# A change to a kernel

A Trainium2 kernel in raw Bass for eight cores. Each change is traced through the code before it is run; then its result is given, and at the end why.

## The inputs

The reference program's inputs, by name, type and shape, before any split over the cores:

~~~text
L0_attn_x: float32 [4, 1024, 256]
L0_attn_Wq: float32 [256, 256]
L0_attn_bq: float32 [256]
L0_attn_Wk: float32 [256, 256]
L0_attn_bk: float32 [256]
L0_attn_Wv: float32 [256, 256]
L0_attn_bv: float32 [256]
L0_attn_W1: float32 [256, 256]
L0_attn_b1: float32 [256]
L0_attn_W2: float32 [1024, 256]
L0_attn_b2: float32 [1024]
L0_attn_W3: float32 [256, 1024]
L0_attn_b3: float32 [256]
L0_ffn_Wq: float32 [256, 256]
L0_ffn_Wk: float32 [256, 256]
L0_ffn_Wv: float32 [256, 256]
L0_ffn_Wo: float32 [256, 256]
L0_ffn_g1: float32 [256]
L0_ffn_b1: float32 [256]
L0_ffn_g2: float32 [256]
L0_ffn_b2: float32 [256]
L0_ffn_Wg: float32 [256, 8]
L0_ffn_W1: float32 [8, 256, 128]
L0_ffn_W2: float32 [8, 128, 256]
~~~

## The kernel

This version passes the check below. Parts that the changes do not touch are left out, as marked.

~~~python
import math
from contextlib import ExitStack
import concourse.bass as bass
from concourse import mybir
ACT = mybir.ActivationFunctionType
ALU = mybir.AluOpType
AX = mybir.AxisListType
F32 = mybir.dt.float32
F32R = mybir.dt.float32r
BF16 = mybir.dt.bfloat16
U32 = mybir.dt.uint32
CORES = 8
P = 128
NB, S, D = 4, 1024, 256
HID = 1024
NH, DK = 16, 16
# ... lines 17 to 19 left out
HALF = 512
C = S // HALF
TH = T // C
# ... lines 23 to 28 left out
SHIFT_ROWS = 2
ROWS = 64
RING = 10
SLOTS = 4
VW = 32
QUARTER = HALF // 4
class LayerNorm:
# ... lines 36 to 67 left out
    def wait_roots(self, eng, g):
        eng.wait_ge(self.rstd_ready, g + 1)
# ... lines 70 to 76 left out
def build(nc, a, out):
    with ExitStack() as ctx:
# ... lines 79 to 98 left out
        def semaphore(name):
            return nc.alloc_semaphore(name)
        ident = sb("ident", [P, P])
# ... lines 102 to 136 left out
        w1_rows, bias_line, ones_line, *h1T, queries1, vh, o_out = region(
            [("w1_rows", [P, K, D], F32), ("bias_line", [1, 4 * D], F32), ("ones_line", [1, P], F32)], [(f"h1T_{n}", [P, K, HALF], F32R) for n in ("hi", "lo")],
                                         [("queries1", [P, NPOS, HALF], F32R), ("vh", [P, 2, T, VW], F32),
                                          ("o_out", [P, 2, QUARTER], F32)])
# ... lines 141 to 150 left out
        col = {n: columns[:, K * (u + 1) + M2:K * (u + 2) + M2] for u, n in enumerate(("g1", "b1", "g2", "b2"))}
        squares = sb("squares", [P, 2, D])
        negated = flat(squares)[0:SHIFT_ROWS * TH, 0:2 * P].bitcast(F32R).rearrange("r (u p) -> r u p", u=2)
# ... lines 154 to 158 left out
        banks = ctx.enter_context(nc.psum_tensor("banks", [P, 8, HALF], F32))
        X, Y = 0, 4
        maxima = sb("maxima", [P, 2, TH])
        shift_parts = sb("shift_parts", [P, 2, SHIFT_ROWS * TH], F32R)
# ... lines 163 to 177 left out
        loaded = {n: semaphore(f"{n}_loaded") for n in weights if n != "WqkT"}
        wqk_loaded = [semaphore(f"wqk_loaded{k}") for k in range(K)]
        turn = {n: i for i, n in enumerate(loaded)}
        first_hi_cut, first_cut = semaphore("wqk_hi_cut"), semaphore("wqk_cut")
        hi_cut, later_cut = (semaphore(f"weights_{n}") for n in ("hi_cut", "later_cut"))
        def load_weights(eng, n):
            eng.dma_start(weights[n][2][:, :, :], a[n].rearrange("(k p) n -> p k n", p=P))\
                .then_inc(loaded[n], 16)
        def cut_weights_hi(act, n):
            hi, lo, raw = weights[n]
            act.wait_ge(loaded[n], 16)
            act.activation(hi[:, :, :], raw[:, :, :], ACT.Copy).then_inc(hi_cut, 1)
        def cut_weights_lo(eng, n):
            hi, lo, raw = weights[n]
            eng.wait_ge(hi_cut, turn[n] + 1)
            eng.tensor_tensor(lo[:, :, :], raw[:, :, :], hi[:, :, :].bitcast(F32), ALU.subtract)\
                .then_inc(later_cut, 1)
        def wait_weights(pe, n):
            pe.wait_ge(later_cut, turn[n] + 1)
        ident_zeroed, ident_ready = semaphore("ident_zeroed"), semaphore("ident_ready")
        consts, ones_set = semaphore("consts_loaded"), semaphore("v_ones_set")
        rows_loaded, rows_spread, rows_copied = (semaphore(f"bias_rows_{n}") for n in ("loaded", "spread", "copied"))
        halves = [range(TH * c, TH * c + TH) for c in range(C)]
        pairs = [range(n, n + 2) for n in range(0, T, 2)]
        own_pairs, PAIRS = pairs[:TH // 2], T // 2
        ln_in = LayerNorm(sb, nc, "ln_in", mhalf, pairs)
        ln_out = LayerNorm(sb, nc, "ln_out", mhalf, pairs)
        ln_z = LayerNorm(sb, nc, "ln_z", mhalf, pairs, once=len(own_pairs), twice=PAIRS)
        ln_m = LayerNorm(sb, nc, "ln_m", mhalf, own_pairs)
        ln_o = LayerNorm(sb, nc, "ln_o", mhalf, [range(t, t + 1) for t in range(TH)])
        x_loaded = [semaphore(f"x_loaded{g}") for g in range(PAIRS)]
        x_normed = semaphore("x_normed")
        xT_ready, xT_hi, xT_lo = (semaphore(f"xT_{n}") for n in ("ready", "hi", "lo"))
        qk_ready, qk_biased = semaphore("qk_ready"), semaphore("qk_biased")
        squared, floored, rnorm_ready = semaphore("squared"), semaphore("floored"), semaphore("rnorm_ready")
        q_scaled = semaphore("q_scaled")
        v_ready, v_hi, v_lo = semaphore("v_ready"), semaphore("v_hi"), semaphore("v_lo")
        fold_ready, fold_hi, fold_lo = semaphore("fold_ready"), semaphore("fold_hi"), semaphore("fold_lo")
        w1_rows_loaded, moved = semaphore("w1_rows_loaded"), semaphore("b1_moved_steps")
        qkT_ready, qkT_hi, qkT_lo = (semaphore(f"qkT_{n}") for n in ("ready", "hi", "lo"))
        tile_ready, f32_done = semaphore("tile_ready"), semaphore("f32_done")
        hi_done, lo_done = semaphore("hi_done"), semaphore("lo_done")
        o_ready, den_inverted, o_done = semaphore("o_ready"), semaphore("den_inverted"), semaphore("o_done")
        h3_ready, h3_biased, h3_normed = semaphore("h3_ready"), semaphore("h3_biased"), semaphore("h3_normed")
        x1_done = semaphore("x1_done")
        prepared, rows_zeroed = semaphore("buffers_prepared"), semaphore("last_rows_zeroed")
        wo_last_loaded, last_ready = semaphore("wo_last_loaded"), semaphore("last_heads_ready")
        wo_added, last_added = semaphore("wo_added"), semaphore("last_heads_added")
        last_scaled, last_part_added = semaphore("last_head_scaled"), semaphore("last_head_part_added")
        a_normed, z_done = semaphore("a_normed"), semaphore("z_done")
        unit_hi, rest_done, again_done = semaphore("unit_hi"), semaphore("rest_done"), semaphore("unit_again")
        unit_ready = semaphore("unit_ready")
        av_ready, av_copied, vh_ready = semaphore("av_ready"), semaphore("av_copied"), semaphore("vh_ready")
        q_loaded = [semaphore(f"q_loaded{n}") for n in range(SLOTS)]
        k_loaded = [semaphore(f"k_loaded{n}") for n in range(SLOTS)]
# ... lines 233 to 239 stand in the diff
        aoT_ready = semaphore("aoT_ready")
        aoT_hi, aoT_lo = semaphore("aoT_hi"), semaphore("aoT_lo")
        wo_ready, m_normed = semaphore("wo_ready"), semaphore("m_normed")
        xfT_ready, xf_done, xf_hi, xf_lo = (semaphore(f"xf_{n}") for n in ("ready", "done", "hi", "lo"))
        gate_ready, choose, gap_exp_done = semaphore("gate_ready"), semaphore("choose"), semaphore("gap_exp_done")
        up_ready, up_hi, up_lo = semaphore("up_ready"), semaphore("up_hi"), semaphore("up_lo")
        down_ready, y_summed, y_normed = semaphore("down_ready"), semaphore("y_summed"), semaphore("y_normed")
        part_scaled, part_added = semaphore("part_scaled"), semaphore("part_added")
        out_done, out_stored = semaphore("out_done"), semaphore("out_stored")
        CUT_P = [0, T]
        CUT_H1 = [2 * T, 2 * T + K + M2]
        CUT_H2 = [2 * T + K, 2 * T + 2 * K + M2]
        CUT_A = 2 * (T + K + M2)
        def bank_of(n):
            if n < 2 * T:
                return X + n % 4
            for c in range(C):
                if CUT_H1[c] <= n < CUT_H1[c] + K:
                    return Y + n - CUT_H1[c]
            return Y + (n - CUT_H2[0]) % 4 if n < CUT_H1[1] else X + (n - CUT_H2[1]) % 4
        AX_BANK = (X, Y + 2)
        UNITS = ((1, 0, 0, 2), (1, 1, 0, 3), (0, 0, 0, 0), (0, 1, 0, 1), (1, 0, 1, 2), (1, 1, 1, 3))
        EARLY_UNITS = 4
        AV_BANK = (4, 5, 0, 1)
        AGAIN_AT = (1, 2)
        def unit_block(n, at):
            which, m, c, _ = UNITS[n]
            return key_blocks[c][:, NPOS * m + at, :] if which else query_blocks[m][:, at, :]
        ST, ST_BANKS, PV = 4, 3, 7
        DIRECT = 2
        WO_BANK, LAST_BANK = 2, ((1, 6, 2, 0), (5, 3, 1, 6))
        GATE_BANK, UP_BANK, DOWN_BANK, FINAL_BANK = 6, (7, 0, 1), (2, 4), (7, 0, 1, 4)
# ... lines 272 to 301 stand in the diff
            return slice(ROWS * g, ROWS * g + many)
        xb = a["x"].rearrange("(t p) d -> p t d", p=P)
        outb = out.rearrange("(t p) d -> p t d", p=P)
        block = ctx.enter_context(nc.Block())
        @block.sync
        def _(sp):
            def load_keys(j, c):
                m, row, to = j // (NH // K), DK * (j % (NH // K)), ROWS * c
                sp.dma_start(k_stack[to:to + STACK, j % SLOTS, :].bitcast(F32),
                             key_blocks[c][row:row + DK, NPOS * m:NPOS * m + NPOS, :].bitcast(F32))\
                    .then_inc(k_loaded[j % SLOTS], 16)
            def load_queries(j):
                m, row = j // (NH // K), DK * (j % (NH // K))
                for g in range(2):
                    sp.dma_start(q_stack[ROWS * g:ROWS * g + STACK, j % SLOTS, :].bitcast(F32),
                                 query_blocks[m][row:row + DK, :, :].bitcast(F32)).then_inc(q_loaded[j % SLOTS], 16)
            def load_shift(j):
                sp.wait_ge(negated_done, j + 1)
                for g in range(2):
                    row = ROWS * g + STACK
                    sp.dma_start(q_stack[row:row + SHIFT_ROWS, j % SLOTS, :].bitcast(F32), negated[:, j % 2, :].bitcast(F32))\
                        .then_inc(shift_loaded[j % SLOTS], 16)
            def load_rows(g):
                two = slice(pairs[g].start, pairs[g].stop)
                sp.dma_start(x_in[:, two, :], xb[:, two, :]).then_inc(x_loaded[g], 16)
            load_rows(0)
            load_rows(1)
            for k in range(K):
                sp.dma_start(wqk_raw[:, k, :], a["WqkT"][P * k:P * k + P, :]).then_inc(wqk_loaded[k], 16)
            load_rows(2)
            load_rows(3)
            load_weights(sp, "Wv")
            load_weights(sp, "W1T")
            sp.dma_start(columns[:, :], a["columns"]).then_inc(consts, 16)
# ... lines 336 to 364 left out
            for j in range(NH):
                if j == NH - SLOTS + 1:
                    for u in range(TH):
                        sp.dma_start(wo_last[VW * u:VW * u + DK, :, 0:D],
                                     a["Uo"][D - DIRECT * DK:D, :].rearrange("(n r) d -> r n d", n=DIRECT))\
                            .then_inc(wo_last_loaded, 16)
                if j + 1 < NH:
                    load_shift(j + 1)
                if j + SLOTS < NH:
# ... lines 374 to 382 left out
        def _(pool):
            pool.memset(mhalf[:, :], -0.5).then_inc(ident_zeroed, 1)
            pool.memset(ident[:, :], 0.0).then_inc(ident_zeroed, 1)
            pool.wait_ge(ident_zeroed, 2)
            pool.affine_select(out=ident[:, :], in_=ident[:, :], compare_op=ALU.not_equal, fill=1.0, base=0,
                               pattern=[[-1, P]], channel_multiplier=1).then_inc(ident_ready, 1)
            pool.memset(ones_line[:, :], 1.0).then_inc(ident_ready, 1)
            for g in range(PAIRS):
                ln_in.roots(pool, g)
            for part, value in zip(v, (1.0, 0.0)):
                pool.memset(part[:, :, D:D + 2].bitcast(F32), value).then_inc(ones_set, 1)
            cut_weights_lo(pool, "Wv")
            cut_weights_lo(pool, "W1T")
            pool.iota(lane[:, :, :], [[0, TH], [1, NE]], base=0, channel_multiplier=0,
                      allow_small_or_imprecise_dtypes=True).then_inc(prepared, 1)
            for c in range(C):
                half = slice(TH * c, TH * c + TH)
                pool.wait_ge(floored, c + 1)
                pool.tensor_tensor(rnorm[:, half, :], ssq_floor[:, half, :],
                                   mhalf[:, 0:2 * TH].rearrange("p (t u) -> p t u", u=2), ALU.pow)\
                    .then_inc(rnorm_ready, 1)
            for n in ("W2T", "W3T", "Uqk", "Uv", "U1", "U2"):
                cut_weights_lo(pool, n)
            for g in range(len(own_pairs)):
                ln_out.roots(pool, g)
            for g in range(len(own_pairs)):
                ln_z.roots(pool, g)
            pool.wait_ge(tile_ready, CUT_A)
            ln_z.wait_roots(pool, len(own_pairs) - 1)
            for g in range(2):
                pool.memset(k_stack[ROWS * g + 32:ROWS * g + ROWS, :, :].bitcast(F32), 1.0).then_inc(prepared, 1)
            pool.wait_ge(prepared, 3)
            pool.memset(vh[:, :, :, :], 1.0).then_inc(prepared, 1)
            for g in range(len(own_pairs), PAIRS):
                ln_out.roots(pool, g)
                ln_z.roots(pool, g)
            for n in range(len(UNITS)):
                pool.wait_ge(unit_hi, n + 1)
                pool.tensor_copy(unit_block(n, AGAIN_AT[UNITS[n][0]]), unit_block(n, 0).bitcast(F32)).then_inc(again_done, 1)
# ... lines 422 to 430 stand in the diff
                    .then_inc(shift_cut, 1)
            def head_values(j):
                if j >= 2:
                    pool.wait_ge(pv_done, 4 * (j - 1))
                pool.tensor_copy(vh[:, j % 2, :, 0:DK], rows_v[:, :, DK * j:DK * j + DK]).then_inc(vh_ready, 1)
            pool.wait_ge(av_copied, T // 2)
            pool.wait_ge(prepared, 4)
            pool.memset(o_rows[:, :, D - DIRECT * DK:D], 0.0).then_inc(rows_zeroed, 1)
            for j in range(NH):
                cut_shift(j)
                head_values(j)
                if 3 <= j < 3 + TH:
                    ln_z.normalise(pool, j - 3, z[:, j - 3, :], tok[:, j - 3, :]).then_inc(z_done, 1)
            late = slice(TH // 2, TH)
            pool.wait_ge(last_scaled, 2)
            pool.wait_ge(last_added, TH)
            pool.tensor_tensor(z[:, late, :], moe_part[:, 0, :, :], z[:, late, :], ALU.add).then_inc(last_part_added, 1)
            for g in range(len(own_pairs)):
                ln_m.roots(pool, g)
            for e in range(NE - 1):
                pool.wait_ge(part_scaled, 2 * (e + 1))
                if e > 0:
                    pool.wait_ge(part_added, e)
                pool.tensor_tensor(y_rows[:, late, :], moe_part[:, e % 2, :, :], (y_rows if e else z)[:, late, :],
                                   ALU.add).then_inc(part_added, 1)
            for t in range(TH):
                ln_o.roots(pool, t)
        @block.scalar
        def _(act):
            def cut_hi(n, hi):
                act.wait_ge(f32_done, n + 1)
                act.activation(hi, f32[:, n % 2, :], ACT.Copy).then_inc(hi_done, 1)
            def make(n, bank, func, **kw):
                if n < CUT_A:
# ... lines 465 to 468 left out
            def x_transposed_hi(c):
                for k in range(K):
                    act.wait_ge(xT_ready, K * c + k + 1)
                    act.activation(xT[0][:, k, HALF * c:HALF * c + HALF], banks[:, X + K * c + k, :], ACT.Copy)\
                        .then_inc(xT_hi, 1)
            def values_hi(n):
                act.wait_ge(v_ready, n + 1)
                act.activation(v[0][:, 2 * n:2 * n + 2, 0:D], banks[:, X + n, :].rearrange("p (u d) -> p u d", u=2),
                               ACT.Copy).then_inc(v_hi, 1)
            def qk_transposed_hi(tiles):
                for n in tiles:
                    which, c, k = 1 - n // (C * K), n // K % 2, n % K
                    act.wait_ge(qkT_ready, n + 1)
                    act.activation((qT, kT)[which][0][:, k, HALF * c:HALF * c + HALF], banks[:, Y + n % 4, :],
                                   ACT.Copy).then_inc(qkT_hi, 1)
            def scale_q(c):
                act.wait_ge(rnorm_ready, c + 1)
                for t in halves[c]:
                    act.activation(qk[:, t, 0:D], qk[:, t, 0:D], ACT.Copy, scale=rnorm[:, t, 0:1])\
# ... lines 488 to 505 left out
            act.activation(bqk_row, banks[:, Y + 2, :], ACT.Copy).then_inc(rows_copied, 1)
            act.activation(bv_row, banks[:, Y + 3, 0:D], ACT.Copy).then_inc(rows_copied, 1)
            act.activation(b3_row[:, :], banks[:, Y + 3, D:2 * D], ACT.Copy).then_inc(rows_copied, 1)
            for k in range(K):
                act.wait_ge(wqk_loaded[k], 16)
                act.activation(wqk[0][:, k, :], wqk_raw[:, k, :], ACT.Copy).then_inc(first_hi_cut, 1)
# ... lines 512 to 516 left out
            act.activation(flat(wv[0]), banks[:, X, :], ACT.Copy).then_inc(fold_hi, 1)
# ... lines 518 to 542 left out
                cut_weights_hi(act, n)
            hidden_2(0)
            hidden_1(1)
            hidden_2(1)
            def attention_input(c):
                for k in range(K):
                    n = CUT_A + K * c + k
                    act.wait_ge(tile_ready, n + 1)
                    make(n, AX_BANK[c] + k, ACT.Identity, bias=col["b1"][:, k:k + 1], scale=col["g1"][:, k:k + 1])
                    cut_hi(n, axT[0][:, k, HALF * c:HALF * c + HALF])
            def unit_first(n):
                which, m, c, bank = UNITS[n]
                act.wait_ge(unit_ready, n + 1)
                act.activation(unit_block(n, 0), banks[:, bank, :], ACT.Copy,
                               scale=1.0 if which else DK ** -0.5).then_inc(unit_hi, 1)
            def values_copied(n):
                act.wait_ge(av_ready, n + 1)
                act.activation(rows_v[:, 2 * n:2 * n + 2, :],
                               banks[:, AV_BANK[n], :].rearrange("p (u d) -> p u d", u=2), ACT.Copy)\
                    .then_inc(av_copied, 1)
            attention_input(0)
            for n in range(EARLY_UNITS):
                unit_first(n)
            attention_input(1)
            values_copied(0)
            values_copied(1)
            for n in range(EARLY_UNITS, len(UNITS)):
                unit_first(n)
            values_copied(2)
            values_copied(3)
            cut_weights_hi(act, "Uo")
            def exponential(j, s):
                n = T * j + s
                act.wait_ge(st_ready, n + 1)
                if n >= RING:
# ... lines 578 to 588 stand in the diff
                act.wait_ge(pv_done, 4 * (j + 1))
                if j >= 2:
                    act.wait_ge(max_ready, STEP["head", j - 2])
                act.activation(o_out[:, j % 2, :], banks[:, PV, 0:QUARTER], ACT.Copy).then_inc(o_copied, 1)
            def attention_hi(k):
                act.wait_ge(aoT_ready, k + 1)
                act.activation(aoT[0][:, k, :], banks[:, k, :], ACT.Copy).then_inc(aoT_hi, 1)
            copy_shift(0)
            for j in range(NH):
                for kt in range(T):
                    exponential(j, kt)
                    if kt == 3 and j + 1 < NH:
                        copy_shift(j + 1)
                    if kt == 3 and j > 0:
                        copy_o(j - 1)
# ... lines 604 to 610 stand in the diff
                    .then_inc(last_scaled, 1)
            for k in range(K):
                act.wait_ge(xfT_ready, k + 1)
                act.activation(xf32[:, k, :], banks[:, k, :], ACT.Identity, bias=col["b2"][:, k:k + 1],
                               scale=col["g2"][:, k:k + 1]).then_inc(xf_done, 1)
            for k in range(K):
                act.wait_ge(xf_done, k + 1)
                act.activation(xfT[0][:, k, :], xf32[:, k, :], ACT.Copy).then_inc(xf_hi, 1)
            def expert_hi(e):
                act.wait_ge(up_ready, e + 1)
                act.activation(hidden[0][:, e, :], banks[:, UP_BANK[e % 3], :], ACT.Relu).then_inc(up_hi, 1)
            def expert_scaled(e):
                act.wait_ge(down_ready, 2 * (e + 1))
                if e >= 2:
                    act.wait_ge(part_added, e - 1)
                for u in range(2):
                    act.activation(moe_part[:, e % 2, u, :], banks[:, DOWN_BANK[e % 2] + 1, D * u:D * u + D], ACT.Copy,
                                   scale=cw[:, 2 + u, e:e + 1]).then_inc(part_scaled, 1)
            act.wait_ge(choose, 6)
            act.activation(gap_exp[:, :], gap[:, :], ACT.Exp).then_inc(gap_exp_done, 1)
            for e in range(3):
                expert_hi(e)
            act.wait_ge(choose, 19)
            for e in range(NE - 1):
                expert_scaled(e)
                if e + 3 < NE:
                    expert_hi(e + 3)
        @block.vector
        def _(dve):
            def cut_lo(n, hi, lo):
                dve.wait_ge(hi_done, n + 1)
                dve.tensor_tensor(lo, f32[:, n % 2, :], hi.bitcast(F32), ALU.subtract).then_inc(lo_done, 1)
            def cut_many(first, tiles, dst):
                for m in tiles:
# ... lines 645 to 794 left out
            unit_rest(4)
            unit_rest(5)
            def tile_maximum(j, q):
                step = STEP["tile", j, q]
                dve.wait_ge(max_ready, step)
                if q == 0 and j >= 2:
                    dve.wait_ge(shift_cut, j - 1)
                dve.tensor_reduce(maxima[:, j % 2, q:q + 1], banks[:, max_bank(step):max_bank(step) + 2, :],
                                  AX.XY, ALU.max).then_inc(max_read, 1)
            def divide_head(j):
                step = STEP["head", j]
                turned = banks[:, max_bank(step), 0:P].rearrange("p (u r) -> p u r", u=TH)
                dve.wait_ge(max_ready, step)
                if j >= NH - DIRECT:
                    dve.reciprocal(inv_sum[:, j % 2, :], turned[:, :, DK]).then_inc(max_read, 1)
                    return
                dve.reciprocal(inv_sum[:, j % 2, :], turned[:, :, DK]).then_inc(inv_done, 1)
                dve.wait_ge(inv_done, j + 1)
                dve.tensor_tensor(o_rows[:, :, DK * j:DK * j + DK], turned[:, :, 0:DK],
                                  inv_sum[:, j % 2, :].unsqueeze(2).to_broadcast([P, TH, DK]), ALU.mult)\
                    .then_inc(max_read, 1)
            def attention_lo(k):
                dve.wait_ge(aoT_hi, k + 1)
                dve.tensor_tensor(aoT[1][:, k, :], banks[:, k, :], aoT[0][:, k, :].bitcast(F32), ALU.subtract)\
                    .then_inc(aoT_lo, 1)
            def add_wo(k, two):
                rows = z[:, 2 * two:2 * two + 2, :]
                dve.wait_ge(wo_ready, 2 * k + two + 1)
                if k > 0:
                    dve.wait_ge(wo_added, two + 1)
                dve.tensor_tensor(rows, banks[:, WO_BANK + two, :].rearrange("p (t d) -> p t d", t=2), rows, ALU.add)\
                    .then_inc(wo_added, 1)
            for q in range(TH):
                tile_maximum(0, q)
# ... lines 829 to 840 stand in the diff
            add_wo(0, 0)
            attention_lo(1)
            add_wo(0, 1)
# ... lines 844 to 850 stand in the diff
                                         scalar=inv_sum[:, n, t:t + 1], in1=z[:, t, :], op0=ALU.mult, op1=ALU.add)\
                    .then_inc(last_added, 1)
            add_wo(1, 1)
            for t in range(TH):
                last_head_row(0, t)
            divide_head(NH - 1)
            for g, some in enumerate(own_pairs):
                for t in some:
                    if t < 2:
                        last_head_row(1, t)
                        dve.wait_ge(last_added, TH + t + 1)
                    else:
                        dve.wait_ge(last_part_added, 1)
                    ln_m.tile_stats(dve, t, z[:, t, :])
                ln_m.moments(dve, g)
            for g, some in enumerate(own_pairs):
                ln_m.wait_roots(dve, g)
                for t in some:
                    ln_m.normalise(dve, t, m_rows[:, t, :], z[:, t, :]).then_inc(m_normed, 1)
            for k in range(K):
                dve.wait_ge(xf_hi, k + 1)
                dve.tensor_tensor(xfT[1][:, k, :], xf32[:, k, :], xfT[0][:, k, :].bitcast(F32), ALU.subtract)\
                    .then_inc(xf_lo, 1)
            def after(step):
                dve.wait_ge(choose, step)
            def step(instruction):
                instruction.then_inc(choose, 1)
            def expert_lo(e):
                dve.wait_ge(up_hi, e + 1)
                dve.scalar_tensor_tensor(out=hidden[1][:, e, :], in0=banks[:, UP_BANK[e % 3], :], scalar=0.0,
                                         in1=hidden[0][:, e, :].bitcast(F32), op0=ALU.max, op1=ALU.subtract)\
                    .then_inc(up_lo, 1)
            dve.wait_ge(gate_ready, 1)
            step(dve.tensor_copy(gate[:, :, :], banks[:, GATE_BANK, 0:TH * NE].rearrange("p (t e) -> p t e", e=NE)))
            after(1)
            for t in range(TH):
                step(dve.max(top[:, t, :], gate[:, t, :]))
            after(5)
            step(dve.tensor_tensor(gap[:, :], top[:, :, 1], top[:, :, 0], ALU.subtract))
            for t in range(TH):
                step(dve.max_index(top_at[:, t, :], top[:, t, :], gate[:, t, :]))
            after(10)
            step(dve.tensor_copy(top_lane[:, :, :], top_at[:, :, 0:2]))
            expert_lo(0)
            dve.wait_ge(gap_exp_done, 1)
            step(dve.tensor_scalar(gap_sum[:, :], gap_exp[:, :], 1.0, None, ALU.add))
            after(12)
            step(dve.reciprocal(share[:, :, 0], gap_sum[:, :]))
            after(13)
            step(dve.tensor_tensor(share[:, :, 1], gap_exp[:, :], share[:, :, 0], ALU.mult))
            for u in range(2):
                step(dve.tensor_tensor(picked[:, u, :, :], lane[:, :, :],
                                       top_lane[:, :, u:u + 1].to_broadcast([P, TH, NE]), ALU.is_equal))
            after(16)
            for u in range(2):
                step(dve.tensor_tensor(weighted[:, u, :, :], picked[:, u, :, :],
                                       share[:, :, u:u + 1].to_broadcast([P, TH, NE]), ALU.mult))
            after(18)
            step(dve.tensor_tensor(cw[:, :, :], weighted[:, 0, :, :], weighted[:, 1, :, :], ALU.add))
# ... lines 910 to 942 left out
        def _(pe):
# ... lines 944 to 952 left out
            def transpose_qk(tiles):
                for n in tiles:
# ... lines 955 to 961 left out
                    for q in range(TH):
                        mm = pe.transpose(banks[:, Y + n % 4, P * q:P * q + P],
                                          qk[:, TH * c + q, D * which + P * k:D * which + P * k + P], ident[:, :])
# ... lines 965 to 1001 left out
            def transpose_o(c):
                pe.wait_ge(o_done, TH * (c + 1))
                for k in range(K):
                    if c == 1:
                        pe.wait_ge(f32_done, CUT_H2[0] + 4 + k + 1)
                    for q in range(TH):
                        mm = pe.transpose(banks[:, Y + k, P * q:P * q + P], tok[:, TH * c + q, P * k:P * k + P],
                                          ident[:, :])
# ... lines 1010 to 1041 left out
            def transpose_x(c, many):
                for q in range(TH):
# ... lines 1044 to 1047 left out
                    for k in range(K):
                        mm = pe.transpose(banks[:, X + K * c + k, P * q:P * q + P], xn[:, t, P * k:P * k + P], ident[:, :])
                        if q == TH - 1:
                            mm.then_inc(xT_ready, 1)
            def keep_warm(bank, many):
                for _ in range(many):
                    pe.transpose(banks[:, bank, 0:P], ident[:, :], ident[:, :])
# ... lines 1055 to 1060 left out
            mm.then_inc(rows_spread, 1)
            keep_warm(Y, WARM[1])
            transpose_x(0, WARM[2])
            keep_warm(Y, WARM[3])
            for t in range(T):
                if t == TH:
                    transpose_x(1, 0)
                    fold_values()
                if t == 2:
                    pe.wait_ge(rows_copied, 3)
                if t >= 4:
                    pe.wait_ge(qk_biased, t - 3)
                for k in range(K):
                    if t == 0:
                        pe.wait_ge(first_cut, k + 1)
                    if t % TH == 0:
                        pe.wait_ge(xT_lo, K * (t // TH) + k + 1)
                    mm = three_products(pe, banks[:, Y + t % 4, :], [w[:, k, P * t:P * t + P] for w in xT],
                                        [m[:, k, :] for m in wqk], k == 0, k == K - 1)
                mm.then_inc(qk_ready, 1)
            values(0)
            transpose_qk(range(2 * K))
            values(1)
            values(2)
            values(3)
            transpose_qk(range(2 * K, 3 * K))
            scores(0, range(T // 2))
            transpose_qk(range(3 * K, 4 * K))
            scores(0, range(T // 2, T))
            attend(0)
            scores(1, range(T))
            transpose_o(0)
            attend(1)
            hidden_2(0)
# ... lines 1095 to 1101 stand in the diff
            def attention_input(c):
                for q in range(TH):
                    t = TH * c + q
                    if c == 1 and q >= 2:
                        fill(Y, FILL_ROWS[q - 2])
                    pe.wait_ge(a_normed, t + 1)
                    if c == 1 and q == 0:
                        pe.wait_ge(h3_biased, T)
                    for k in range(K):
                        mm = pe.transpose(banks[:, AX_BANK[c] + k, P * q:P * q + P], a_rows[:, t, P * k:P * k + P],
                                          ident[:, :])
                        if q == TH - 1:
                            mm.then_inc(tile_ready, 1)
            def project_unit(n):
                which, m, c, bank = UNITS[n]
                pe.wait_ge(lo_done, CUT_A + K * (c + 1))
                if n >= EARLY_UNITS:
                    pe.wait_ge(rest_done, n - EARLY_UNITS + 1)
                first = D * which + P * m
                for k in range(K):
                    mm = three_products(pe, banks[:, bank, :], [w[:, k, first:first + P] for w in uqk],
                                        [x[:, k, HALF * c:HALF * c + HALF] for x in axT], k == 0, k == K - 1)
                mm.then_inc(unit_ready, 1)
            def project_values(n):
                if AV_BANK[n] >= Y:
                    pe.wait_ge(h3_biased, TH + n + 1)
                else:
                    pe.wait_ge(rest_done, n + 1)
                for u in range(2):
                    t = 2 * n + u
                    for k in range(K):
                        mm = three_products(pe, banks[:, AV_BANK[n], D * u:D * u + D],
                                            [w[:, k, P * t:P * t + P] for w in axT], [m[:, k, :] for m in uv],
                                            k == 0, k == K - 1)
                mm.then_inc(av_ready, 1)
            mlp_out(1, (4,))
            attention_input(0)
            mlp_out(1, (5, 6, 7))
            wait_weights(pe, "Uqk")
            wait_weights(pe, "Uv")
            for n in range(EARLY_UNITS):
                project_unit(n)
            attention_input(1)
            project_values(0)
            project_values(1)
            project_unit(4)
            project_unit(5)
            project_values(2)
            project_values(3)
            def max_tile(j, q):
                step, slot = STEP["tile", j, q], j % SLOTS
                if q == 0:
                    pe.wait_ge(q_loaded[slot], 16 * 2 * (j // SLOTS + 1))
                    pe.wait_ge(k_loaded[slot], 16 * C * (j // SLOTS + 1))
# ... lines 1156 to 1173 stand in the diff
                    pe.wait_ge(shift_loaded[slot], 16 * 2 * (j // SLOTS + 1))
                if n >= ST_BANKS:
                    pe.wait_ge(exp_done, n - ST_BANKS + 1)
                pe.matmul(banks[:, ST + n % ST_BANKS, :], k_stack[rows, slot, column:column + P], q_stack[rows, slot, :],
                          start=True, stop=True).then_inc(st_ready, 1)
            def weigh_values(j, s):
# ... lines 1180 to 1185 stand in the diff
                    mm = pe.matmul(banks[VW * u:VW * u + VW, PV, 0:QUARTER], vh[:, j % 2, key_tile(s), :],
                                   probs[:, (T * j + s) % RING, QUARTER * u:QUARTER * u + QUARTER],
                                   start=s == 0, stop=s == T - 1)
                if s % 2 == 1:
                    mm.then_inc(pv_done, 1)
# ... lines 1191 to 1197 stand in the diff
                for u in range(TH):
                    if (n, u) == (0, 1):
                        pe.wait_ge(exp_done, NH * T - 2)
# ... lines 1201 to 1207 stand in the diff
                              start=True, stop=True).then_inc(last_ready, 1)
            def wo_rows(k, two):
                pe.wait_ge(aoT_lo, k + 1)
                if k > 0:
                    pe.wait_ge(wo_added, two + 1)
                for t in (2 * two, 2 * two + 1):
                    mm = three_products(pe, banks[:, WO_BANK + two, D * (t % 2):D * (t % 2) + D],
                                        [w[:, k, P * t:P * t + P] for w in aoT], [m[:, k, :] for m in uo],
                                        True, True)
                mm.then_inc(wo_ready, 1)
            def transpose_o_rows(k):
# ... lines 1219 to 1242 stand in the diff
                        if s >= 0:
# ... lines 1244 to 1258 stand in the diff
                        wo_rows(1, 0)
                    if (j, i) == (NH - 1, 3):
                        wo_rows(1, 1)
            last_head(0)
            for s in range(T - 4, T):
                weigh_values(NH - 1, s)
            pe.wait_ge(exp_done, NH * T)
            transpose_head(NH - 1)
            pe.wait_ge(wo_added, 2 * K)
            last_head(1)
            fill(PV, FILL_TAIL[0])
            for q in range(TH):
                if q == 2:
                    fill(PV, FILL_TAIL[1])
                pe.wait_ge(m_normed, q + 1)
                for k in range(K):
                    mm = pe.transpose(banks[:, k, P * q:P * q + P], m_rows[:, q, P * k:P * k + P], ident[:, :])
                    if q == TH - 1:
                        mm.then_inc(xfT_ready, 1)
            fill(PV, FILL_TAIL[2])
            pe.wait_ge(xf_done, K)
            for t in range(TH):
                for k in range(K):
                    mm = pe.matmul(banks[:, GATE_BANK, NE * t:NE * t + NE], xf32[:, k, P * t:P * t + P], wg[:, k, :],
                                   start=k == 0, stop=k == K - 1)
            mm.then_inc(gate_ready, 1)
            def expert_up(e):
                if e >= 3:
                    pe.wait_ge(up_lo, e - 2)
                for k in range(K):
                    mm = three_products(pe, banks[:, UP_BANK[e % 3], :], [w[:, k, EH * e:EH * e + EH] for w in u1],
                                        [m[:, k, :] for m in xfT], k == 0, k == K - 1)
                mm.then_inc(up_ready, 1)
            def expert_down(e):
# ... lines 1293 to 1323 left out
def kernel(**inputs):
    import numpy as np
    import concourse.bacc as bacc
    from concourse.bass_utils import run_bass_kernel_spmd
# ... lines 1328 to 1334 left out
    for core in range(CORES):
# ... lines 1336 to 1338 left out
    run = run_bass_kernel_spmd(nc, maps, core_ids=list(range(CORES)))
    return np.stack([np.concatenate([run.results[C * b + c]["out"] for c in range(C)]) for b in range(NB)])
~~~

## The check

Each version is built for the chip and then run in the instruction-level simulator with its race detector on. The run must end, and the outputs must be finite and agree with the reference within bounds. A version can fail by a data race, a semaphore race, a deadlock, NaN or inf, wrong values, a read of memory that it has not written, or a refusal by the build. The simulator fills memory that was never written with NaN and refuses most reads of bytes that still belong to an earlier tile. The race detector takes semaphore waits and drains, with what follows from them, as order. Queue order serves between TensorE's matmuls and transposes, except in the row-tile case below; on another engine it does not order a compute instruction's write after an earlier compute instruction's read, whatever the distance. It also counts as data races, when nothing orders them, two engines on one PSUM bank and 32-partition quadrant, reads included; two matmuls from different row tiles of one tiling mode into one bank and quadrant; and two Pool instructions in which different Q7 cores both read or both write the same 16 partitions, the cores being counted from each operand's start partition. A wait on an engine's compute instruction covers its earlier compute instructions. Most reads of SBUF or PSUM bytes last written under another tensor's name are refused, padding included.

## Change 1, to the kernel above

~~~diff
--- before.py
+++ after.py
@@ -233,7 +233,7 @@
         shift_loaded = [semaphore(f"shift_loaded{n}") for n in range(SLOTS)]
         max_ready, max_read = semaphore("max_ready"), semaphore("max_read")
         shift_hi_done, shift_cut = semaphore("shift_hi_done"), semaphore("shift_cut")
-        negated_done = semaphore("negated_done")
+        maxima_turned, negated_done = semaphore("maxima_turned"), semaphore("negated_done")
         st_ready, exp_done, pv_done = semaphore("st_ready"), semaphore("exp_done"), semaphore("pv_done")
         o_copied = semaphore("o_copied")
         inv_done = semaphore("inv_done")
@@ -272,30 +272,17 @@
         def last_out(n, t):
             return banks[:, LAST_BANK[n][t], 0:D]
         def max_bank_turns():
-            yield from (("tile", 0, q) for q in range(TH))
-            yield "maxima", 0
-            yield from (("tile", 1, q) for q in range(TH))
+            for j in range(2):
+                yield from (("tile", j, q) for q in range(TH))
             for j in range(NH - 2):
-                yield "tile", j + 2, 0
-                yield "maxima", j + 1
-                yield "tile", j + 2, 1
-                yield "tile", j + 2, 2
+                yield from (("tile", j + 2, q) for q in range(TH))
                 if j > 0:
                     yield "head", j - 1
-                yield "tile", j + 2, 3
-            yield from (("maxima", NH - 1), ("head", NH - 3), ("head", NH - 2), ("head", NH - 1))
-        TURNS = list(max_bank_turns())
-        STEP = {turn: n + 1 for n, turn in enumerate(TURNS)}
-        READ = {turn: n + 1 for n, turn in enumerate(t for t in TURNS if t[0] != "maxima")}
+            yield from (("head", j) for j in range(NH - 3, NH))
+        STEP = {turn: n + 1 for n, turn in enumerate(max_bank_turns())}
         LATE_BANK = {STEP["head", NH - 3]: 3, STEP["head", NH - 2]: 0, STEP["head", NH - 1]: 4}
         def max_bank(step):
             return LATE_BANK.get(step, 2 * ((step - 1) % 2))
-        def wait_turn(eng, step):
-            turn = TURNS[step - 1]
-            if turn[0] == "maxima":
-                eng.wait_ge(negated_done, turn[1] + 1)
-            else:
-                eng.wait_ge(max_read, READ[turn])
         def key_tile(s):
             return s // 2 + TH * (s % 2)
         def group_rows(g, many):
@@ -422,9 +409,9 @@
             cut_weights_lo(pool, "Uo")
             def cut_shift(j):
                 parts = shift_parts[:, j % 2, :].rearrange("p (n t) -> p n t", n=SHIFT_ROWS)
-                pool.wait_ge(max_read, READ["tile", j, TH - 1])
+                pool.wait_ge(max_read, STEP["tile", j, TH - 1])
                 if j >= 2:
-                    pool.wait_ge(max_ready, STEP["maxima", j - 2])
+                    pool.wait_ge(maxima_turned, j - 1)
                 pool.tensor_copy(parts[:, 0, :], maxima[:, j % 2, :]).then_inc(shift_hi_done, 1)
                 pool.wait_ge(shift_hi_done, j + 1)
                 pool.tensor_tensor(parts[:, 1, :], maxima[:, j % 2, :], parts[:, 0, :].bitcast(F32), ALU.subtract)\
@@ -578,11 +565,10 @@
                     act.wait_ge(pv_done, (n - RING) // 2 + 1)
                 act.activation(probs[:, n % RING, :], banks[:, ST + n % ST_BANKS, :], ACT.Exp).then_inc(exp_done, 1)
             def copy_shift(j):
-                step = STEP["maxima", j]
-                act.wait_ge(max_ready, step)
+                act.wait_ge(maxima_turned, j + 1)
                 if j >= 2:
                     act.wait_ge(shift_loaded[(j - 2) % SLOTS], 16 * 2 * ((j - 2) // SLOTS + 1))
-                act.activation(negated[:, j % 2, :], banks[0:SHIFT_ROWS * TH, max_bank(step), 0:P], ACT.Copy,
+                act.activation(negated[:, j % 2, :], banks[0:SHIFT_ROWS * TH, PV, QUARTER:QUARTER + P], ACT.Copy,
                                scale=-1.0)\
                     .then_inc(negated_done, 1)
             def copy_o(j):
@@ -604,7 +590,7 @@
                     if (j, kt) in ((NH - 2, 4), (NH - 1, 1)):
                         attention_hi(j - (NH - 2))
             copy_o(NH - 1)
-            act.wait_ge(max_read, READ["head", NH - 1])
+            act.wait_ge(max_read, STEP["head", NH - 1])
             for t in (2, 3):
                 act.wait_ge(last_ready, TH + t + 1)
                 act.activation(moe_part[:, 0, t - 2, :], last_out(1, t), ACT.Copy, scale=inv_sum[:, 1, t:t + 1])\
@@ -829,12 +815,10 @@
             for q in range(TH):
                 tile_maximum(1, q)
             for j in range(NH - 2):
-                tile_maximum(j + 2, 0)
-                tile_maximum(j + 2, 1)
-                tile_maximum(j + 2, 2)
+                for q in range(TH):
+                    tile_maximum(j + 2, q)
                 if j > 0:
                     divide_head(j - 1)
-                tile_maximum(j + 2, 3)
             attention_lo(0)
             divide_head(NH - 3)
             dve.wait_ge(z_done, TH)
@@ -844,7 +828,7 @@
             add_wo(1, 0)
             divide_head(NH - 2)
             def last_head_row(n, t):
-                dve.wait_ge(max_read, READ["head", NH - DIRECT + n])
+                dve.wait_ge(max_read, STEP["head", NH - DIRECT + n])
                 dve.wait_ge(last_ready, TH * n + t + 1)
                 dve.wait_ge(*((wo_added, K + t // 2 + 1), (last_added, t + 1))[n])
                 dve.scalar_tensor_tensor(out=z[:, t, :], in0=last_out(n, t),
@@ -1095,7 +1079,7 @@
             transpose_o(1)
             mlp_out(0, range(TH))
             hidden_2(1)
-            FILL_ROWS, FILL_LOADS, FILL_MAXIMA, FILL_TAIL = (8, 3), 6, 3, (14, 3, 5)
+            FILL_ROWS, FILL_LOADS, FILL_MAXIMA, FILL_TURN, FILL_TAIL = (8, 3), 8, 3, 5, (14, 3, 5)
             def fill(bank, many):
                 for _ in range(many):
                     pe.matmul(banks[:, bank, :], uqk[0][:, 0, 0:P], uqk[0][:, 1, :], start=True, stop=True)
@@ -1156,18 +1140,16 @@
                 if step <= 2:
                     pe.wait_ge((av_copied, rest_done)[step - 1], (T // 2, len(UNITS))[step - 1])
                 else:
-                    wait_turn(pe, step - 2)
+                    pe.wait_ge(max_read, step - 2)
                 for g in range(2):
                     rows = group_rows(g, STACK)
                     mm = pe.matmul(banks[:, max_bank(step) + g, :], q_stack[rows, slot, P * q:P * q + P],
                                    k_stack[rows, slot, :], start=True, stop=True)
                 mm.then_inc(max_ready, 1)
             def transpose_maxima(j):
-                step = STEP["maxima", j]
-                wait_turn(pe, step - 2)
                 pe.wait_ge(shift_cut, j + 1)
-                pe.transpose(banks[0:SHIFT_ROWS * TH, max_bank(step), 0:P], shift_parts[:, j % 2, :].bitcast(F32), ident[:, :])\
-                    .then_inc(max_ready, 1)
+                pe.transpose(banks[0:SHIFT_ROWS * TH, PV, QUARTER:QUARTER + P], shift_parts[:, j % 2, :].bitcast(F32),
+                             ident[:, :]).then_inc(maxima_turned, 1)
             def transposed_scores(j, s):
                 n, slot, rows, column = T * j + s, j % SLOTS, group_rows(s % 2, STACK + SHIFT_ROWS), P * (s // 2)
                 if s == 0:
@@ -1180,6 +1162,7 @@
                 pe.wait_ge(exp_done, T * j + s + 1)
                 if s == 0:
                     pe.wait_ge(vh_ready, j + 1)
+                    pe.wait_ge(negated_done, min(j + 2, NH))
                     if j > 0:
                         pe.wait_ge(o_copied, j)
                 for u in range(4):
@@ -1191,7 +1174,7 @@
             def transpose_head(j):
                 step = STEP["head", j]
                 pe.wait_ge(o_copied, j + 1)
-                wait_turn(pe, step - 2)
+                pe.wait_ge(max_read, step - 2)
                 pe.transpose(banks[:, max_bank(step), 0:P], o_out[:, j % 2, :], ident[:, :]).then_inc(max_ready, 1)
             def last_head(n):
                 pe.wait_ge(wo_last_loaded, 16 * TH)
@@ -1201,7 +1184,7 @@
                     if (n, u) == (0, 2):
                         pe.wait_ge(wo_added, K + 1)
                     if (n, u) == (0, 3):
-                        pe.wait_ge(max_read, READ["head", NH - DIRECT])
+                        pe.wait_ge(max_read, STEP["head", NH - DIRECT])
                     if n == 1 and u >= 2:
                         pe.wait_ge(last_added, u - 1)
                     pe.matmul(last_out(n, u), o_out[VW * u:VW * u + DK, n, :], wo_last[VW * u:VW * u + DK, n, 0:D],
@@ -1219,24 +1202,21 @@
                 for u in range(TH):
                     mm = pe.transpose(banks[:, k, P * u:P * u + P], o_rows[:, u, P * k:P * k + P], ident[:, :])
                 mm.then_inc(aoT_ready, 1)
-            fill(PV, FILL_LOADS)
+            fill(ST, FILL_LOADS)
             for q in range(TH):
                 max_tile(0, q)
-                fill(PV, FILL_MAXIMA)
+                fill(ST, FILL_MAXIMA)
+            fill(ST, FILL_TURN)
             transpose_maxima(0)
             for q in range(TH):
                 max_tile(1, q)
-                fill(PV, FILL_MAXIMA)
+                fill(ST, FILL_MAXIMA)
             pe.wait_ge(prepared, 4)
             for j in range(NH):
                 more = j + 2 < NH
                 for i in range(T // 2):
                     transposed_scores(j, 2 * i)
                     transposed_scores(j, 2 * i + 1)
-                    if i == 1 and j + 1 < NH:
-                        transpose_maxima(j + 1)
-                    if i == 3 and j > 0:
-                        transpose_head(j - 1)
                     if more:
                         max_tile(j + 2, i)
                     for s in (2 * i - 4, 2 * i - 3):
@@ -1244,15 +1224,19 @@
                             weigh_values(j, s)
                         elif j > 0:
                             weigh_values(j - 1, T + s)
+                    if i == 1 and j + 1 < NH:
+                        transpose_maxima(j + 1)
+                    if i == 3 and j > 0:
+                        transpose_head(j - 1)
                     if (j, i) == (NH - 2, 2):
-                        pe.wait_ge(negated_done, NH)
+                        pe.wait_ge(max_read, STEP["tile", NH - 1, TH - 1])
                         transpose_o_rows(0)
                     if (j, i) == (NH - 2, 3):
                         wait_weights(pe, "Uo")
                         wo_rows(0, 0)
                     if (j, i) == (NH - 1, 0):
                         pe.wait_ge(rows_zeroed, 1)
-                        pe.wait_ge(max_read, READ["head", NH - 3])
+                        pe.wait_ge(max_read, STEP["head", NH - 3])
                         transpose_o_rows(1)
                         wo_rows(0, 1)
                     if (j, i) == (NH - 1, 2):
~~~

### Trace

1. The hunks in order:
 - A semaphore `maxima_turned` is added.
 - The turn list loses its "maxima" entries, "head" entries move behind all four tiles, and `TURNS`, `READ` and `wait_turn` go.
 - Pool `cut_shift`: waits become `max_read` at `STEP[...]` and `maxima_turned, j - 1`.
 - ACT `copy_shift`: waits on `maxima_turned` and reads bank PV=7, columns 128:256, partitions 0..7.
 - ACT tail, DVE `last_head_row` and PE `last_head`: `READ` becomes `STEP`.
 - DVE loop: four tiles, then `divide_head(j - 1)`.
 - PE fill counts change, and `FILL_TURN` is new.
 - PE `max_tile` and `transpose_head` wait `max_read, step - 2`. `transpose_maxima` writes PV.
 - `weigh_values` gains `negated_done, min(j + 2, NH)` at s == 0.
 - Fills before the head loop move from PV (7) to ST (4).
 - `transpose_maxima` and `transpose_head` move behind the weighing. The waits before `transpose_o_rows` change.

2. Turn numbering, with T=8, TH=4, NH=16. Heads 0 and 1 give steps 1..8. Trip j=0 gives 9..12. Trips j=1..13 give five steps each, 13..77. The tail is 78, 79, 80 for heads 13, 14, 15. In trip j=13, tiles (15,0..3) are 73..76 and head 12 is 77. DVE runs tiles 0, tiles 1, then tiles j+2 followed by `divide_head(j - 1)`, then 13, 14, 15, which is the same order. PE issues `max_tile(j + 2, i)` for i=0..3, then `transpose_head(j - 1)` at i == 3, also the same. Each step has one `max_ready` and one `max_read`, so `STEP` is now the right count for both. That closes.

3. Does the maxima transpose in bank 7 break the accumulation there? By the Trainium skill's PSUM page, a `first_mm` write clears the bits of the whole bank on the quadrants touched, here quadrant 0. In head j, i == 1, the weighing loop gives s = -2, -1, so `weigh_values(j - 1, 6)` and `(j - 1, 7)`, which end group j-1. Only then comes `transpose_maxima(j + 1)`. Group j begins at i == 2 with s=0 and `start=s == 0`. The transpose falls between groups, and the data in columns 0:128 stays. At j=0 no group is open at all. `transpose_maxima(0)` is earlier still. No partial sum is lost.

4. Does PE's write to bank 7 meet ACT's reads of it? `copy_o(j - 1)` is behind `copy_shift(j + 1)` on ACT at kt == 3, and that waits `maxima_turned, j + 2`, so transpose j+1 has finished first. The next PE write to bank 7 is `weigh_values(j, 0)`, behind `negated_done, min(j + 2, NH)` (copy_shift(j+1)) and `o_copied, j`. For `transpose_maxima(1)` against `copy_shift(0)`: both use columns 128:256 of bank 7. PE reaches transpose 1 after `transposed_scores(0, 0)`, which at s == 0 waits `shift_loaded[slot], 32`. That load follows `negated_done`, through `load_shift`, whose call for head 0 is among left-out lines, but head 0's shift can only come from it. Closed.

5. Is there a cycle? ACT at (j, kt=3) needs transpose j+1. PE before it needs exp_done 8j+1 for scores (j,3), exp_done 8j for weighing (j-1,7), `max_read` for tile (j+2,1), and `shift_cut, j + 2`. Pool gives that cut after tile (j+1,3) is read and `maxima_turned, j`. Its preceding `head_values(j)` needs pv_done 4(j-1), issued in head j-1. DVE tile (j+2,0) needs shift_cut j+1, which is earlier. The `shift_parts` reuse wait `maxima_turned, j - 1` is exactly transpose j-2. No cycle appears.

6. Fills now write bank ST=4. Who last used bank 4? `AV_BANK = (4, 5, 0, 1)`: `project_values(0)` writes its result there, and ACT `values_copied(0)` reads `banks[:, AV_BANK[0], :]` into `rows_v`. After `project_values(3)`, PE executes only function definitions and then `fill(ST, FILL_LOADS)`, eight matmuls over all 512 columns and all partitions of bank 4. `fill` contains no wait. The wait `av_copied, T // 2` is inside `max_tile(0, 0)`, which comes after that fill.

7. Can an earlier PE wait cover the copy? After `project_values(0)` PE waits in `project_values(1)` for h3_biased 6, in `project_unit(4)` and `(5)` for rest_done 1 and 2 and lo_done, and in `project_values(2)` and `(3)` for rest_done 3 and 4. These are DVE increments. Units 0..3 have their ACT part in `for n in range(EARLY_UNITS): unit_first(n)`, and ACT reaches `values_copied(0)` only after `attention_input(1)`. So rest_done 4 needs `unit_hi` 4 at most, not `av_copied` 1. The body of `unit_rest` is left out, but the printed order gives it no reason to wait on the value copies. PE's `lo_done` wait concerns the cuts of axT, done before `values_copied(0)` on ACT. Thus the fill and the ACT read of bank 4 have no order. In the old code these fills went to bank 7, which `values_copied` never reads. This is a PSUM bank conflict, and the values could also be overwritten.

8. A correction of scope: the later `fill(ST, FILL_MAXIMA)` calls come after `max_tile(0, 0)` and so after av_copied 4, so they are safe. Only the eight `FILL_LOADS` matmuls are exposed.

9. The tail: at (14, i=2) PE runs `pe.wait_ge(max_read, STEP["tile", NH - 1, TH - 1])`, which is 76, then `transpose_o_rows(0)` writes bank 0, columns 0:512. Which bank has head 12? Step 77 is not in `LATE_BANK`, so `2 * ((77 - 1) % 2)` = 0. DVE `divide_head(12)` reads bank 0, columns 0:128, and signals max_read 77, after tile (15,3). A wait for 76 does not cover it.

10. Does another wait cover 77? `negated_done, 16` in `weigh_values(14, 0)` follows maxima_turned 16, shift_cut 16 and max_read 76 only. `o_copied, 14` follows PE's and ACT's own work, and `max_ready` in `copy_o` counts PE writes, not DVE reads. `transpose_head(13)` comes at i == 3, later. Formerly head 12 preceded tile (15,3), so `negated_done, NH` covered its read. The reorder removed that. This is a second unordered pair on one bank, wholly in printed lines.

11. The rest of the tail: `transpose_o_rows(1)` waits for head 13's step 78, which covers 77. `last_head` u == 3 waits STEP head 14 = 79, and the ACT tail waits 80. These close.

12. Weighing: the PV reuse, turn counts and cycles hold. Two bank conflicts stand: the first fill into bank 4 against ACT `values_copied(0)`, met first, and `transpose_o_rows(0)` against DVE `divide_head(12)` on bank 0, which depends on no left-out line. Both are missing orders, so the race detector should report a data race, whatever the timing.

Verdict before the run: it fails with a data race (chance of passing: 3 in 100).

### Result

The version failed with a data race.

~~~text
PsumBankConflict: PSUM bank conflict (core 0): PE WRITE(banks) and the earlier Activation READ(banks) both use PSUM bank 4, partitions 0-31, and nothing orders them: the earlier instruction is Activation instruction #140 and engine PE is only synchronized with Activation instructions through #139.
Prior Instruction I-761 : ACT Activation wait:S[av_ready]>=1 out=[dt.float32@rows_v_set:[[2048, 128], [1, 512]]] in=[dt.float32@banks_set+2048:[[4096, 128], [1, 512]], 0, 1, 0] func=ActivationFunctionType.Copy  update:S[av_copied]++1
Current Instruction I-3140 :  PE Matmult out=[dt.float32@banks_set+2048:[[4096, 128], [1, 512]]] in=[dt.float32r@wqk_hi_set+512:[[1024, 128], [1, 512]], dt.float32r@wqk_hi_set:[[1024, 128], [1, 128]]] start_tensor_calc=True stop_tensor_calc=True tile_size=(128, 128) tile_position=(0, 0) 
~~~

## Trying a fix

Steps 6 and 7: I-3140 is the `fill(ST, FILL_LOADS)` matmul on bank 4; I-761, Activation #140, is `values_copied(0)`, while PE has only #139. Pre-turn filling can return to PV. Step 9's second fault needs `max_read` 77, head 12's read, before `transpose_o_rows(0)`.

~~~diff
--- before.py
+++ after.py
@@ -1203,5 +1203,5 @@
                     mm = pe.transpose(banks[:, k, P * u:P * u + P], o_rows[:, u, P * k:P * k + P], ident[:, :])
                 mm.then_inc(aoT_ready, 1)
-            fill(ST, FILL_LOADS)
+            fill(PV, FILL_LOADS)
             for q in range(TH):
                 max_tile(0, q)
@@ -1230,5 +1230,5 @@
                         transpose_head(j - 1)
                     if (j, i) == (NH - 2, 2):
-                        pe.wait_ge(max_read, STEP["tile", NH - 1, TH - 1])
+                        pe.wait_ge(max_read, STEP["head", NH - 4])
                         transpose_o_rows(0)
                     if (j, i) == (NH - 2, 3):
~~~

The first fill uses bank 7 as in the passing kernel, before any maxima are turned; later ST fills follow `av_copied` 4. Count 77 covers head 12's bank 0 read. No cycle appears: `transpose_head(12)` is issued at (13, 3), and DVE reaches its division without needing `transpose_o_rows(0)`. The remaining risk is a left-out line that relied on the old turn order, which seems small. Chance of passing: 88 in 100.

The patched version passed the check.

The pass confirms that the two hunks together remove the reported conflict; the patched version was not run on a chip. Both add real order or separation, so the patch cures. It gives up the move of `FILL_LOADS` to `ST`, and `transpose_o_rows(0)` now also waits for head 12's read. The other fills and the new turn order stay. No run tested the second hunk alone, and the message showed only the first fault, so its need rests on the printed count.

## Why change 1 failed

The deciding rule is in the check: two engines on one bank and quadrant need an order, reads included. Before the change the first fill went to bank 7, which the value copies never read. The Trainium skill's page on PSUM adds that a TensorE write against a ScalarE read raises `PSUM_COLLISION` with wrong data. A chip is thus exposed whenever the copy is late; how often was not run.

The trace in hindsight. The forecast was right, and steps 6 and 7 decided it. Step 7 rested on the left-out body of `unit_rest`, and step 4 on the left-out call that loads head 0's shift; the message settles the first, not the second. The second fault of steps 9 and 10 recounts, but no message shows it. The patched version does not have it, since `STEP["head", NH - 4]` is 77.

To carry over. When warm-up matmuls are moved to another PSUM bank, find the last access, read or write, by every other engine to that bank in the quadrants that the fill writes, and check that waits, direct or through other engines, order it before the first fill. When turns are reordered, recount which reads each count-based wait still covers.
